# A change to a kernel

A Trainium2 kernel in raw Bass for eight cores. Each change is traced through the code before it is run; then its result is given, and at the end why.

## The inputs

From the reference program:

~~~python
kernel_name = 'mk_adj_ffn_d1_adj_r2_69e2d6'
~~~

The reference program's inputs, by name, type and shape, before any split over the cores:

~~~text
x: float32 [8, 1024, 256]
adj: int32 [8, 1024, 1024]
L0_gnn_attn_w: float32 [3, 512]
L0_gnn_attn_b: float32 [3]
L0_gnn_W1: float32 [3, 256, 1024]
L0_gnn_b1: float32 [3, 1024]
L0_gnn_W2: float32 [3, 1024, 256]
L0_gnn_b2: float32 [3, 256]
L0_gnn_g1: float32 [3, 256]
L0_gnn_beta1: float32 [3, 256]
L0_gnn_g2: float32 [3, 256]
L0_gnn_beta2: float32 [3, 256]
L0_ffn_ln_g: float32 [256]
L0_ffn_ln_b: float32 [256]
L0_ffn_attn_w: float32 [256, 256]
L0_ffn_attn_b: float32 [256]
L0_ffn_gate_w: float32 [8, 256]
L0_ffn_fc1_w: float32 [8, 1024, 256]
L0_ffn_fc1_b: float32 [8, 1024]
L0_ffn_fc2_w: float32 [8, 256, 1024]
L0_ffn_fc2_b: float32 [8, 256]
L0_ffn_next_w: float32 [256, 256]
L0_ffn_next_b: float32 [256]
~~~

## The kernel

This version passes the check below. Parts that the changes do not touch are left out, as marked.

~~~python
from contextlib import ExitStack
import concourse.bass as bass
from concourse import mybir
P = 128
F32 = mybir.dt.float32
BF16 = mybir.dt.bfloat16
F16 = mybir.dt.float16
I32 = mybir.dt.int32
ALU = mybir.AluOpType
ACT = mybir.ActivationFunctionType
CORES = 8
EPS = 1e-5
SLOPE = 0.2
NOT_NBR = 2.0 ** 100
LEAST = -(2.0 ** 120)
W_SCALE, IN_SCALE = 2.0 ** 8, 2.0 ** 4
def adj_ffn_kernel(nc, x, adj, attn_rows, attn_b, w1, w2, bias1, b2_rows, rows, norm_cols, ffn_cols, out_cols,
                   attn_w, next_w, eye, out):
    N, D = x.shape
    NT = N // P
    L = attn_rows.shape[0]
    KD = D // P
    STAGES = w1.shape[0]
    HID = w1.shape[2]
    KH = HID // P
    UR = 4
    U = UR * P
    HALVES = NT // UR
    GNN = L * HALVES
    W_SLOTS = 3
    HID_BUFS = 3
    W_CHUNK, W_BUFS = 1024, 4
    W1_CHUNKS = KD * HID // W_CHUNK
    CHUNKS = 2 * W1_CHUNKS
    assert HALVES == 2 and STAGES == L + HALVES and N == NT * P
    with ExitStack() as ctx:
        def sb(name, shape, dt=F32):
            return ctx.enter_context(nc.sbuf_tensor(name, shape, dt))
        def sem(name):
            return ctx.enter_context(nc.semaphore(name))
        X = sb("X", [P, NT, D + 1])
# ... lines 42 to 51 left out
        row_s = sb("row_s", [P, L, 4, D])
        attn_row = sb("attn_row", [P, L, 2, D])
# ... lines 54 to 56 left out
        ident = sb("ident", [P, P])
# ... lines 58 to 63 left out
        attn_bias = sb("attn_bias", [P, L])
# ... lines 65 to 75 left out
        G = sb("G", [P, NT])
        H = sb("H", [P, NT])
# ... lines 78 to 83 left out
        NORMS = 4
        stats = sb("stats", [P, NORMS, NT, 6])
        mv = sb("mv", [P, NORMS, NT, 2])
        var_e = sb("var_e", [P, NORMS, NT])
        rstd = sb("rstd", [P, NORMS, NT])
        shift = sb("shift", [P, NORMS, NT])
        neg_half = sb("neg_half", [P, NT])
        eps_row = sb("eps_row", [P, NT])
        act_tick = sb("act_tick", [P, 1])
        far_col = sb("far_col", [P, 1])
        prob_words = prob[:, :, :, :].rearrange("p a t u -> p (a t u)")
        adj_in = prob_words.bitcast(I32).rearrange("p (t n) -> p t n", t=NT)
        hid = prob_words[:, 0:KH * U].bitcast(F16).rearrange("p (k i u) -> p k i u", k=KH, i=2)
        late = prob_words[:, NT * U:2 * NT * U].rearrange("p (s d u) -> p s d u", d=KD, u=U)
        xfT, nT, x1T = late[:, 0], late[:, 1], late[:, 2:4]
        nbr_words = nbr[:, :, :].rearrange("p t n -> p (t n)").bitcast(F32).rearrange("p (s t d) -> p s t d", s=2, d=D)
# ... lines 100 to 104 left out
        agg = [ctx.enter_context(nc.psum_tensor(f"agg{i}", [P, 512], F32)) for i in range(UR)]
        ff = [ctx.enter_context(nc.psum_tensor(f"ff{i}", [P, 512], F32)) for i in range(2)]
        work = [ctx.enter_context(nc.psum_tensor(f"work{i}", [P, 512], F32)) for i in range(2)]
# ... lines 108 to 112 left out
        sum_bank = (agg, (ff[0], ff[1], agg[0], agg[1]))
        def nbr_bank(it):
            return (agg[0], agg[1], agg[3], agg[0])[it] if it < UR else work[0]
        x_loaded = [sem(f"x_loaded{i}") for i in range(HALVES)]
        adj_loaded = [sem(f"adj_loaded{i}") for i in range(NT)]
        attn_in = sem("attn_in")
        attn_row_in = sem("attn_row_in")
        rows_in = sem("rows_in")
        consts_in = sem("consts_in")
        chunk_in = [sem(f"chunk_in{i}") for i in range(W_BUFS)]
        xin_loaded = sem("xin_loaded")
        stored = sem("stored")
        ident_ready = sem("ident_ready")
        norm_consts = sem("norm_consts")
        ones_set = sem("ones_set")
        far_set = sem("far_set")
        cols_scaled = sem("cols_scaled")
        b2_added = sem("b2_added")
        nbr_made = sem("nbr_made")
        nbr_ready = sem("nbr_ready")
# ... lines 133 to 137 left out
        START = NORMS
        xn_ready = [sem(f"xn_ready{i}") for i in range(HALVES)]
        s_ready = sem("s_ready")
        s_done = sem("s_done")
        s_copied = sem("s_copied")
        cols_ready = sem("cols_ready")
        guard_ready = sem("guard_ready")
# ... lines 145 to 186 left out
        table_loaded = sem("table_loaded")
# ... lines 188 to 191 left out
        def splits(l):
            return ((0, CHUNKS + W1_CHUNKS), (CHUNKS + W1_CHUNKS, 3 * CHUNKS), (3 * CHUNKS, 4 * CHUNKS),
                    (4 * CHUNKS, STAGES * CHUNKS))[l]
        DVE_MASKS = [((0,) if l == 0 else (UR,), (2, 4, 7) if l == 0 else (3,))[half] for l in range(L) for half in range(HALVES)]
        def masks_before(u, t, by_dve):
            by = lambda v, n: sum((i in DVE_MASKS[v]) == by_dve for i in range(n))
            return sum(by(v, NT) for v in range(u)) + by(u, t + 1)
        OUT_COLS = (((0, U),), ((0, U // 2), (U // 2, U)))
        y_bank = (ff, work)
        next_bank = ((agg[2], agg[3]), (agg[0], agg[1]))
        def rows_of(tensor, t0, n):
            return tensor[t0 * P:(t0 + n) * P, :].rearrange("(t p) d -> p t d", p=P)
        @block.sync
        def _(sp):
            def load_chunk(c):
                s, i = divmod(c, CHUNKS)
                if c >= W_BUFS:
                    sp.wait_ge(w_split, c - W_BUFS + 1)
                if i < W1_CHUNKS:
                    k = W_CHUNK // HID
                    src = w1[s].rearrange("(k p) n -> p k n", p=P)[:, i * k:(i + 1) * k]
                else:
                    k = W_CHUNK // D
                    src = w2[s].rearrange("(k p) n -> p k n", p=P)[:, (i - W1_CHUNKS) * k:(i - W1_CHUNKS + 1) * k]
                sp.dma_start(chunk[:, c % W_BUFS].rearrange("p (k n) -> p k n", k=k), src).then_inc(chunk_in[c % W_BUFS], 16)
            sp.dma_start(X[:, 0:UR, 0:D], rows_of(x, 0, UR)).then_inc(x_loaded[0], 16)
            sp.dma_start(attn_row[:, 0:1], attn_rows[0:1].partition_broadcast(P)).then_inc(attn_row_in, 16)
            sp.dma_start(X[:, UR:NT, 0:D], rows_of(x, UR, UR)).then_inc(x_loaded[1], 16)
            sp.dma_start(ident[:], eye).then_inc(attn_in, 16)
            sp.dma_start(attn_bias[:], attn_b.partition_broadcast(P)).then_inc(attn_in, 16)
            for t in range(NT):
                sp.dma_start(adj_in[:, (t + UR) % NT], adj[t * P:(t + 1) * P, :]).then_inc(adj_loaded[t], 16)
            for dst, src in ((h[:, 0:L], b2_rows.partition_broadcast(P)), (row_s[:], rows.partition_broadcast(P))):
                sp.dma_start(dst, src).then_inc(rows_in, 16)
            for c in range(CHUNKS):
                load_chunk(c)
            for dst, src in ((bias1s[:], bias1), (norm_col[:], norm_cols), (ffn_col[:], ffn_cols), (out_col[:], out_cols),
                             (attn_row[:, 1:L], attn_rows[1:L].partition_broadcast(P)),
                             (attn_ws[:], attn_w.rearrange("(k p) n -> p k n", p=P)),
                             (next_ws[:], next_w.rearrange("(k p) n -> p k n", p=P))):
                sp.dma_start(dst, src).then_inc(consts_in, 16)
            for c in range(CHUNKS, (STAGES - 1) * CHUNKS):
                load_chunk(c)
            sp.wait_ge(guard_ready, GNN)
            sp.dma_start(x_in, rows_of(x, 0, NT)).then_inc(xin_loaded, 16)
            for c in range((STAGES - 1) * CHUNKS, STAGES * CHUNKS):
                load_chunk(c)
            for f in range(HALVES):
                for i, (a, b) in enumerate(OUT_COLS[f]):
                    for n in range(KD):
                        sp.wait_ge(out_ready, (f + i) * KD + n + 1)
                        sp.dma_start(out[n, :, f * U + a:f * U + b], oT[:, f, n, a:b]).then_inc(stored, 16)
            sp.wait_ge(stored, (1 + HALVES) * KD * 16)
        @block.gpsimd
        def _(pool):
            steps = [0]
            def step(ins):
                steps[0] += 1
                ins.then_inc(pool_step, 1)
                pool.wait_ge(pool_step, steps[0])
            def power(kind, a, b, count):
                which = kind % NORMS
                pool.wait_ge(var_ready[kind], count)
                step(pool.tensor_tensor(var_e[:, which, a:b], mv[:, which, a:b, 1], eps_row[:, a:b], ALU.add))
                pool.tensor_tensor(rstd[:, which, a:b], var_e[:, which, a:b], neg_half[:, a:b], ALU.pow)\
                    .then_inc(rstd_ready[kind], 1)
            def own_edge(it):
                pool.wait_ge(nbr_made, it + 1)
                own = nbr[:, it, it * P:(it + 1) * P]
                pool.tensor_tensor(own, own, off_diag[:], ALU.mult).then_inc(nbr_ready, 1)
            def mask(u, t):
                l, half = divmod(u, HALVES)
                if t in DVE_MASKS[u]:
                    return
                if l == 0:
                    pool.wait_ge(nbrt_ready, (half + 1) * UR)
                pool.wait_ge(t_ready, u * NT + t + 1)
                pool.tensor_tensor(prob[:, 1 - half, t], prob[:, 1 - half, t], nbr_t[:, t, half * U:(half + 1) * U], ALU.subtract)\
                    .then_inc(masked, 1)
            def add_b2(u, r):
                l, half = divmod(u, HALVES)
                t = half * UR + r
                pool.wait_ge(turn_done, (u + 1) * KD)
                step(pool.tensor_tensor(h[:, t], h[:, t], row_s[:, l, 0], ALU.mult))
                pool.tensor_tensor(h[:, t], h[:, t], row_s[:, l, 1], ALU.add).then_inc(eb_ready, 1)
            def affine(u, r):
                l, half = divmod(u, HALVES)
                t = half * UR + r
                pool.wait_ge(z_ready, u * UR + r + 1)
                step(pool.tensor_tensor(X[:, t, 0:D], h[:, t], row_s[:, l, 2], ALU.mult))
                pool.tensor_tensor(X[:, t, 0:D], X[:, t, 0:D], row_s[:, l, 3] if l < L - 1 else x_in[:, t], ALU.add)\
                    .then_inc(x_ready, 1)
            pool.memset(neg_half[:], -0.5).then_inc(norm_consts, 1)
            pool.memset(eps_row[:], EPS).then_inc(norm_consts, 1)
            pool.wait_ge(norm_consts, 2)
            power(START, 0, UR, 1)
            pool.wait_ge(attn_in, 2 * 16)
            pool.tensor_copy(ident16[:], ident[:]).then_inc(ident_ready, 1)
            step(pool.tensor_scalar(off_diag[:], ident[:], -1.0, 1.0, ALU.mult, ALU.add))
            power(START, UR, NT, 2)
            for it in range(UR):
                own_edge(it)
            pool.wait_ge(cols_ready, 1)
            for t in range(UR):
                pool.tensor_scalar(X[:, t, 0:D], X[:, t, 0:D], mv[:, 0, t, 0:1], rstd[:, 0, t:t + 1], ALU.subtract, ALU.mult)\
                    .then_inc(xn_ready[0], 1)
            for it in range(UR, UR + 2):
                own_edge(it)
            pool.wait_ge(rows_in, 2 * 16)
            for i in range(L):
                ins = pool.tensor_tensor(row_s[:, i, 1], row_s[:, i, 1], h[:, i], ALU.add)
            ins.then_inc(b2_added, 1)
            own_edge(UR + 2)
            for l in range(L):
                A, B = HALVES * l, HALVES * l + 1
                for t in range(UR if l else 0, NT):
                    mask(A, t)
                    if l == 0 and t == 1:
                        own_edge(UR + 3)
                for t in range(NT):
                    mask(B, t)
                for r in range(UR):
                    power(0, r, r + 1, A * UR + r + 1)
                for r in range(UR):
                    power(0, UR + r, UR + r + 1, B * UR + r + 1)
                    if l == L - 1 and r % 2:
                        pool.wait_ge(xin_loaded, 16)
                        for t in range(UR + 2) if r == 1 else range(UR + 2, NT):
                            step(pool.tensor_tensor(x_in[:, t], x_in[:, t], row_s[:, l, 3], ALU.add))
                if l == 0:
                    pool.wait_ge(b2_added, 1)
                for r in range(UR):
                    add_b2(A, r)
# ... lines 325 to 353 left out
        def _(dve):
# ... lines 355 to 357 left out
            def step(ins):
                steps[0] += 1
                ins.then_inc(dve_step, 1)
                return steps[0]
            def need(n):
                dve.wait_ge(dve_step, n)
            def reduce(in0, in1, op0, op1, start, accum):
                junks[0] += 1
                slot = junks[0] % 2
                if junk_steps[slot]:
                    need(junk_steps[slot])
                n = in0.shape[-1]
                junk_steps[slot] = step(dve.tensor_tensor_reduce(junk[:, slot, 0:n], in0, in1, 1.0, start, op0, op1, accum))
                return junk_steps[slot]
            def ask_rstd(kind, t, src, done=True):
                which = kind % NORMS
                need(step(dve.bn_stats(stats[:, which, t], src)))
                ins = dve.bn_aggr(mv[:, which, t], stats[:, which, t])
                if done:
                    ins.then_inc(var_ready[kind], 1)
            def make_shift(kind, a, b):
                which = kind % NORMS
                dve.scalar_tensor_tensor(shift[:, which, a:b], mv[:, which, a:b, 0], -1.0, rstd[:, which, a:b], ALU.mult, ALU.mult)\
                    .then_inc(shift_ready[kind], 1)
            def normalise(t):
                dve.tensor_scalar(X[:, t, 0:D], X[:, t, 0:D], mv[:, 0, t, 0:1], rstd[:, 0, t:t + 1], ALU.subtract, ALU.mult)\
                    .then_inc(xn_ready[1], 1)
            def columns(l, half):
                a, b = half * UR, (half + 1) * UR
                dve.wait_ge(s_ready, l * NT + b)
                step(dve.tensor_scalar(s8[:, a:b], s_ij[:, a:b, 1], 1.0 - SLOPE, None, ALU.mult))
                step(dve.tensor_scalar(s2[:, a:b], s_ij[:, a:b, 1], SLOPE, None, ALU.mult))
                dve.tensor_scalar(c8[:, a:b], s_ij[:, a:b, 0], attn_bias[:, l:l + 1], 1.0 - SLOPE, ALU.add, ALU.mult)\
                    .then_inc(cols_ready, 1)
            def row_max(l, half, it):
                if l == 0:
                    dve.wait_ge(nbr_ready, it + 1)
                copied = it in LATE_ROWS[l] and (l == 0 or half == 0)
                if copied:
                    dve.wait_ge(s_copied, l + HALVES if l else half + 1)
                dve.wait_ge(s_done, l * HALVES + half + 1)
                s_row = first_s[:, half] if copied else s_bank[half][:, 0:U]
                if half:
                    need(first_max[it])
                n = reduce(s_row, nbr[:, it, half * U:(half + 1) * U], ALU.subtract, ALU.max,
                           u_half[:, 0, it:it + 1] if half else LEAST, u_half[:, half, it:it + 1])
                if not half:
                    first_max[it] = n
            first_max = [0] * NT
            LATE_ROWS = (range(UR, NT), range(UR + 2, NT), range(UR + 2, NT))
            def make_guard(a, b, um, g, h, done):
                c = c8[:, a:b]
                need(steps[0])
                step(dve.scalar_tensor_tensor(g_part[:, a:b], um, -SLOPE, c, ALU.mult, ALU.add))
                need(step(dve.scalar_tensor_tensor(h_part[:, a:b], um, -1.0, c, ALU.mult, ALU.subtract)))
                step(dve.scalar_tensor_tensor(g, um, -1.0, g_part[:, a:b], ALU.mult, ALU.min))
                dve.scalar_tensor_tensor(h, um, -SLOPE, h_part[:, a:b], ALU.mult, ALU.min).then_inc(done, 1)
            def guard(u):
                a, b = u % HALVES * UR, (u % HALVES + 1) * UR
                dve.wait_ge(cols_ready, u + 1)
                make_guard(a, b, u_half[:, 1, a:b], G[:, a:b], H[:, a:b], guard_ready)
                if u >= HALVES and u % HALVES == 0:
                    need(steps[0])
                    dve.tensor_tensor(G_drop[:], G[:, a:b], near_G[:], ALU.subtract).then_inc(drop_ready, 1)
            def guard_near(l):
                dve.wait_ge(cols_ready, l * HALVES + 1)
                make_guard(0, UR, u_half[:, 0, 0:UR], near_G[:], near_H[:], near_guard)
            def scores(u, t):
                l, half = divmod(u, HALVES)
                bank = g_bank[half]
                if l and half == 0 and t < UR:
                    bank = near_g_bank
                    if t == 0:
                        dve.wait_ge(near_bcast, l)
                        dve.wait_ge(near_h_copied, l)
                        dve.wait_ge(cols_ready, l * HALVES + 1)
                elif t == (UR if l and half == 0 else 0):
                    dve.wait_ge(bcast_done, u + 1)
                    dve.wait_ge(h_copied, u + 1)
                    dve.wait_ge(cols_ready, (l + 1) * HALVES if u else 1)
                if u == 0 and t == UR:
                    dve.wait_ge(cols_ready, HALVES)
                dve.scalar_tensor_tensor(prob[:, 1 - half, t], bank[:, 0:U], s8[:, t:t + 1], H_row[:, half], ALU.add, ALU.max)\
                    .then_inc(t_ready, 1)
                if t in DVE_MASKS[u]:
                    if u < HALVES:
                        dve.wait_ge(nbrt_ready, (half + 1) * UR)
                    dve.wait_ge(t_ready, u * NT + t + 1)
                    dve.tensor_tensor(prob[:, 1 - half, t], prob[:, 1 - half, t], nbr_t[:, t, half * U:(half + 1) * U], ALU.subtract)\
                        .then_inc(dve_masked, 1)
            def first_sums(u, rows):
# ... lines 449 to 458 left out
                if u == 0:
                    dve.wait_ge(b2_added, 1)
                sums = [near_sum[:, r] if near else sum_bank[half][r] for r in range(UR)]
                tile = [half * UR + r for r in range(UR)]
# ... lines 463 to 466 left out
                for r in rows:
                    need(done[r])
                    dve.scalar_tensor_tensor(h[:, tile[r]], sums[r][:, 0:D], rden[:, tile[r]:tile[r] + 1], X[:, tile[r], 0:D],
                                             ALU.mult, ALU.add).then_inc(agg_moved, 1)
                for r in rows:
                    dve.wait_ge(agg_moved, u * UR + r + 1)
# ... lines 473 to 476 left out
            def first_shift(u, r):
                dve.wait_ge(rstd_ready[0], u * UR + r + 1)
                t = u % HALVES * UR + r
                make_shift(0, t, t + 1)
            def turned_low(u, d):
                l, half = divmod(u, HALVES)
                dve.wait_ge(hT_high, u * KD + d + 1)
                n = step(dve.scalar_tensor_tensor(hT_rest[:, d], turn_bank[d][:, 0:U], norm_col[:, l, 0, d:d + 1],
                                                  inT[:, half, 0, d], ALU.mult, ALU.subtract))
                need(n)
                dve.tensor_scalar(inT[:, half, 1, d], hT_rest[:, d], norm_col[:, l, 1, d:d + 1], None, ALU.add)\
                    .then_inc(hT_low, 1)
            def hidden_low(u, k):
                dve.wait_ge(hid_high, u * KH + k + 1)
                dve.tensor_tensor(hid[:, k, 1], hid32[:, (u * KH + k) % HID_BUFS], hid[:, k, 0], ALU.subtract).then_inc(hid_low, 1)
            def split_low(c):
                s, i = divmod(c, CHUNKS)
                w, i = divmod(i, W1_CHUNKS)
                a, b = i * W_CHUNK, (i + 1) * W_CHUNK
                high, low = [(w1s, w2s)[w][:, s % W_SLOTS, j].rearrange("p k n -> p (k n)")[:, a:b] for j in range(2)]
                dve.wait_ge(w_high, c + 1)
                dve.scalar_tensor_tensor(low, chunk[:, c % W_BUFS], W_SCALE, high, ALU.mult, ALU.subtract).then_inc(w_split, 1)
            def second_sum(u, r):
                l, half = divmod(u, HALVES)
                t = half * UR + r
                n = u * UR + r + 1
                dve.wait_ge(sums_done, n)
                dve.wait_ge(eb_ready, n)
                dve.scalar_tensor_tensor(h[:, t], ff[r % 2][:, 0:D], 1.0 / W_SCALE, h[:, t], ALU.mult, ALU.add)\
                    .then_inc(ff_moved, 1)
# ... lines 507 to 519 left out
            def second_shift(u, r):
                l, half = divmod(u, HALVES)
                t = half * UR + r
                if l + 1 < L:
                    need(steps[0])
                dve.wait_ge(rstd_ready[1], u * UR + r + 1)
                if l + 1 < L:
                    dve.tensor_scalar(s_ij[:, t], s_mid[:, t], rstd[:, 1, t:t + 1], None, ALU.mult).then_inc(s_ready, 1)
                make_shift(1, t, t + 1)
            def front_stats(f, r):
                dve.wait_ge(x_ready, (GNN - HALVES + f) * UR + r + 1)
                ask_rstd(2, f * UR + r, X[:, f * UR + r, 0:D])
            def front_first(f, r):
                t = f * UR + r
                dve.wait_ge(rstd_ready[2], t + 1)
                dve.tensor_scalar(h[:, t], X[:, t, 0:D], mv[:, 2, t, 0:1], rstd[:, 2, t:t + 1], ALU.subtract, ALU.mult)\
                    .then_inc(n1_ready, 1)
                dve.wait_ge(n1_ready, t + 1)
                ask_rstd(3, t, h[:, t])
            def front_shift(f, r):
                t = f * UR + r
                dve.wait_ge(rstd_ready[3], t + 1)
                make_shift(3, t, t + 1)
            def front_second(f, r):
                t = f * UR + r
                dve.wait_ge(rstd_ready[3], t + 1)
                dve.tensor_scalar(z2[:, t], h[:, t], mv[:, 3, t, 0:1], rstd[:, 3, t:t + 1], ALU.subtract, ALU.mult)\
                    .then_inc(front_ready, 1)
            def attention_out(f):
                for d in range(KD):
                    dve.wait_ge(attn_done, f * KD + d + 1)
                    dve.wait_ge(front_moved, f * 3 * KD + d + 1)
                    n = step(dve.scalar_tensor_tensor(xfT[:, d], work[d][:, 0:U], ffn_col[:, 2, d:d + 1], xfT[:, d],
                                                      ALU.add, ALU.add))
                    need(n)
                    need(step(dve.tensor_scalar(inT[:, f, 0, d], xfT[:, d], IN_SCALE, None, ALU.mult)))
                    dve.scalar_tensor_tensor(inT[:, f, 1, d], xfT[:, d], IN_SCALE, inT[:, f, 0, d], ALU.mult, ALU.subtract)\
                        .then_inc(xa_split, 1)
            def output(f):
                dve.wait_ge(front_moved, (f + 1) * 3 * KD)
                for i, (a, b) in enumerate(OUT_COLS[f]):
                    for n in range(KD):
                        dve.wait_ge(o_gelu, (f + i) * KD + n + 1)
                        dve.tensor_tensor(oT[:, f, n, a:b], oT[:, f, n, a:b], x1T[:, f, n, a:b], ALU.add).then_inc(out_ready, 1)
            def score_rows(part):
                if part == 0:
# ... lines 566 to 570 left out
                if part == 1:
                    for i in range(1, L):
                        for w in range(2):
                            step(dve.tensor_tensor(attn_row[:, i, w], attn_row[:, i, w], row_s[:, i - 1, 2], ALU.mult))
                if part == 2:
                    need(steps[0])
                    step(dve.tensor_reduce(neg_sum[:, 1:L], attn_row[:, 1:L], mybir.AxisListType.X, ALU.add))
                if part == 3:
                    need(steps[0])
                    step(dve.tensor_tensor(attn_bias[:, 1:L], attn_bias[:, 1:L], k_dot[:, 1:L, 1], ALU.add))
                    need(step(dve.tensor_scalar(neg_sum[:, 1:L], neg_sum[:, 1:L], -1.0, None, ALU.mult)))
            def start_dots(w, a, b):
                for t in range(a, b):
                    reduce(X[:, t, 0:D], attn_row[:, 0, w], ALU.mult, ALU.add, 0.0, s_raw[:, t, w:w + 1])
            def start_scores(w, a, b):
                need(steps[0])
                need(step(dve.scalar_tensor_tensor(s_mid[:, a:b, w], mv[:, 0, a:b, 0], neg_sum[:, 0, w:w + 1], s_raw[:, a:b, w],
                                                   ALU.mult, ALU.subtract)))
                dve.wait_ge(rstd_ready[START], HALVES)
                return dve.scalar_tensor_tensor(s_ij[:, a:b, w], s_mid[:, a:b, w], -1.0, rstd[:, 0, a:b], ALU.mult, ALU.mult)
            dve.memset(X[:, :, D:D + 1], 1.0).then_inc(ones_set, 1)
            dve.memset(far_col[:], NOT_NBR).then_inc(far_set, 1)
            for half in range(HALVES):
                tiles = range(half * UR, (half + 1) * UR)
                dve.wait_ge(x_loaded[half], 16)
                for t in tiles:
                    step(dve.bn_stats(stats[:, 0, t], X[:, t, 0:D]))
                need(steps[0])
                for t in tiles:
                    ins = dve.bn_aggr(mv[:, 0, t], stats[:, 0, t])
                ins.then_inc(var_ready[START], 1)
                if half == 0:
                    dve.wait_ge(attn_row_in, 16)
                    step(dve.tensor_reduce(neg_sum[:, 0:1], attn_row[:, 0:1], mybir.AxisListType.X, ALU.add))
                start_dots(1, half * UR, (half + 1) * UR)
            start_scores(1, 0, NT).then_inc(s_ready, NT)
            start_dots(0, 0, UR)
            need(step(start_scores(0, 0, UR)))
            dve.wait_ge(attn_in, 2 * 16)
            columns(0, 0)
            for l in range(L):
                A, B = HALVES * l, HALVES * l + 1
                chunks = iter(range(*splits(l)))
                if l == 0:
                    for it in range(0, UR, 2):
                        for half in range(HALVES):
                            row_max(l, half, it)
                            row_max(l, half, it + 1)
                    guard(A)
                    start_dots(0, UR, NT)
                    scores(A, 0)
                    need(step(start_scores(0, UR, NT)))
                    columns(0, 1)
                    for t in range(1, NT):
                        scores(A, t)
                        if t <= UR:
                            normalise(UR + t - 1)
                            for it in (UR + (t - 1) // 2 * 2, UR + (t - 1) // 2 * 2 + 1):
                                row_max(l, (t - 1) % 2, it)
                        if t == UR:
                            guard(B)
                else:
                    late = LATE_ROWS[l]
                    for it in range(UR):
                        row_max(l, 1, it)
                    guard(A)
                    scores(A, UR - 1)
                    row_max(l, 1, UR)
                    scores(A, UR)
                    row_max(l, 1, UR + 1)
                    scores(A, UR + 1)
                    for it in late:
                        row_max(l, 0, it)
                        if it == late[0]:
                            scores(A, UR + 2)
                        row_max(l, 1, it)
                    guard(B)
                    scores(A, UR + 3)
# ... lines 649 to 751 left out
        @block.scalar
        def _(act):
            tables = [0]
            def table(function):
                if tables[0]:
                    act.wait_ge(table_loaded, tables[0])
                act.activation(act_tick[:], ident[:, 0:1], function).then_inc(table_loaded, 1)
                tables[0] += 1
            def normalise(kind, count, dst, src, t, done):
                which = kind % NORMS
                act.wait_ge(shift_ready[kind], count)
                act.activation(dst, src, ACT.Identity, scale=rstd[:, which, t:t + 1], bias=shift[:, which, t:t + 1])\
                    .then_inc(done, 1)
            def neighbours(it):
                act.wait_ge(adj_loaded[it], 16)
                act.activation(nbr[:, it], adj_in[:, (it + UR) % NT], ACT.Relu, scale=-NOT_NBR, bias=far_col[:, 0:1]).then_inc(nbr_made, 1)
            def neighbours_turned(it):
                act.wait_ge(nbrt_done, it + 1)
                src = nbr_bank(it)[:, :].bitcast(BF16).rearrange("p (t n) -> p t n", n=P)
                act.activation(nbr_t[:, :, it * P:(it + 1) * P], src, ACT.Copy).then_inc(nbrt_ready, 1)
            def copy_s(l, half):
                if l == 0:
                    act.wait_ge(guard_ready, 1)
                else:
                    act.wait_ge(ff_moved, (l * HALVES - 1) * UR + 1)
                act.activation(first_s[:, half], s_bank[half][:, 0:U], ACT.Copy).then_inc(s_copied, 1)
            def copy_h(u):
                act.wait_ge(h_bcast, u + 1)
                if u >= HALVES and u % HALVES == 0:
                    act.wait_ge(t_ready, u * NT + UR)
                act.activation(H_row[:, u % HALVES], h_bank[:, 0:U], ACT.Copy).then_inc(h_copied, 1)
            def copy_near_h(l):
                act.wait_ge(near_h_bcast, l)
                act.activation(H_row[:, 0], near_h_bank[:, 0:U], ACT.Copy).then_inc(near_h_copied, 1)
            def make_factor(l):
                act.wait_ge(drop_ready, l)
                act.activation(factor[:], G_drop[:], ACT.Exp).then_inc(factor_ready, 1)
            def move_near(l, r):
                act.wait_ge(near_agg_done, (l - 1) * UR + r + 1)
                act.activation(near_sum[:, r], agg[r][:, 0:D + 1], ACT.Copy).then_inc(near_moved, 1)
            def exps(u, t):
                by_dve = t in DVE_MASKS[u]
                act.wait_ge(dve_masked if by_dve else masked, masks_before(u, t, by_dve))
                act.activation(prob[:, 1 - u % HALVES, t], prob[:, 1 - u % HALVES, t], ACT.Exp, bias=s2[:, t:t + 1])\
                    .then_inc(probs_ready, 1)
            def first_norm(u, r):
                t = u % HALVES * UR + r
                normalise(0, u * UR + r + 1, h[:, t], h[:, t], t, h_ready)
            def second_norm(u, r):
                t = u % HALVES * UR + r
                normalise(1, u * UR + r + 1, h[:, t], h[:, t], t, z_ready)
            def turned(u):
                l, half = divmod(u, HALVES)
                for d in range(KD):
                    act.wait_ge(turn_done, u * KD + d + 1)
                    act.activation(inT[:, half, 0, d], turn_bank[d][:, 0:U], ACT.Identity,
                                   scale=norm_col[:, l, 0, d:d + 1], bias=norm_col[:, l, 1, d:d + 1]).then_inc(hT_high, 1)
            def gelu(u, k):
                n = u * KH + k
                stage = u // HALVES if u < GNN else L + u - GNN
                act.wait_ge(hid_done, n + 1)
                if n >= HID_BUFS:
                    act.wait_ge(hid_low, n - HID_BUFS + 1)
                act.activation(hid32[:, n % HID_BUFS], work[k % 2][:, 0:U], ACT.Gelu, bias=bias1s[:, stage, k:k + 1],
                               scale=1.0 / (W_SCALE * IN_SCALE)).then_inc(gelu_done, 1)
            def hidden_high(u, k):
                n = u * KH + k
                act.wait_ge(gelu_done, n + 1)
                act.activation(hid[:, k, 0], hid32[:, n % HID_BUFS], ACT.Copy).then_inc(hid_high, 1)
            def hidden(u, k):
                if k == KH - 1:
                    hidden_high(u, k - 1)
                gelu(u, k)
                if 0 < k < KH - 1:
                    hidden_high(u, k - 1)
                if k == KH - 1:
                    hidden_high(u, k)
            def split_high(c):
                s, i = divmod(c, CHUNKS)
                w, i = divmod(i, W1_CHUNKS)
                high = (w1s, w2s)[w][:, s % W_SLOTS, 0].rearrange("p k n -> p (k n)")[:, i * W_CHUNK:(i + 1) * W_CHUNK]
                act.wait_ge(chunk_in[c % W_BUFS], (c // W_BUFS + 1) * 16)
                act.activation(high, chunk[:, c % W_BUFS], ACT.Copy, scale=W_SCALE).then_inc(w_high, 1)
            def front_second(f, r):
                t = f * UR + r
                normalise(3, t + 1, z2[:, t], h[:, t], t, front_ready)
            def front_moves(f, a, b):
                for i in range(a, b):
                    which, d = divmod(i, KD)
                    act.wait_ge(front_done, f * 3 * KD + i + 1)
                    if which == 0:
                        act.activation(xfT[:, d], agg[d][:, 0:U], ACT.Copy).then_inc(front_moved, 1)
                    elif which == 1:
                        act.activation(nT[:, d], agg[2 + d][:, 0:U], ACT.Identity, scale=ffn_col[:, 0, d:d + 1],
                                       bias=ffn_col[:, 1, d:d + 1]).then_inc(front_moved, 1)
                    else:
                        act.activation(x1T[:, f, d], agg[d][:, 0:U], ACT.Copy).then_inc(front_moved, 1)
            def expert_out(f, d, i=0):
                a, b = OUT_COLS[f][i]
                act.wait_ge(sums_done, GNN * UR + (f + i) * KD + d + 1)
                act.activation(yT[:, d, a:b], y_bank[i][d][:, 0:b - a], ACT.Identity, scale=1.0 / W_SCALE, bias=out_col[:, f, d:d + 1])\
                    .then_inc(yT_ready, 1)
            def last_gelu(f, i=0):
                a, b = OUT_COLS[f][i]
                for n in range(KD):
                    act.wait_ge(next_done, (f + i) * KD + n + 1)
                    act.activation(oT[:, f, n, a:b], next_bank[i][n][:, 0:b - a], ACT.Gelu, bias=out_col[:, HALVES, n:n + 1])\
                        .then_inc(o_gelu, 1)
            act.wait_ge(attn_in, 2 * 16)
            table(ACT.Exp)
            act.wait_ge(far_set, 1)
            for it in range(UR):
                neighbours(it)
            for it in range(UR):
                neighbours_turned(it)
            for it in range(2):
                neighbours(UR + it)
            for half in range(HALVES):
                copy_s(0, half)
            for l in range(L):
                A, B = HALVES * l, HALVES * l + 1
                chunks = iter(range(*splits(l)))
                if l:
                    make_factor(l)
                copy_h(A)
# ... lines 877 to 880 left out
                for t in range(UR if l else 0, NT):
                    exps(A, t)
                    if l and t == UR:
                        for r in range(UR):
                            move_near(l, r)
                    if l and UR < t:
                        split_high(next(chunks))
                    if t == (UR, NT - 2, NT - 2)[l]:
                        copy_h(B)
                    if l == 0 and t < 2:
                        neighbours(UR + 2 + t)
                    if l == 0 and t < UR - 1:
                        neighbours_turned(UR + 1 + t)
                for t in range(NT):
                    exps(B, t)
                    if l == 0 and t % 2:
                        split_high(next(chunks))
# ... lines 898 to 964 left out
        def _(pe):
            def turn_neighbours(it):
                pe.wait_ge(nbr_ready, it + 1)
                if it == UR - 1 or it > UR:
                    pe.wait_ge(nbrt_ready, it if it > UR else 1)
                bank = nbr_bank(it)[:, :].bitcast(BF16)
                for t in range(NT):
                    ins = pe.transpose(bank[:, t * P:(t + 1) * P], nbr[:, it, t * P:(t + 1) * P], ident16[:])
                ins.then_inc(nbrt_done, 1)
            def s_rows(l, half):
                for r in range(UR):
                    t = half * UR + r
                    pe.wait_ge(s_ready, l * NT + t + 1)
                    ins = pe.transpose(s_bank[half][:, r * P:(r + 1) * P], s_ij[:, t, 1:2].to_broadcast([P, P]), ident[:])
                ins.then_inc(s_done, 1)
            def broadcast(u):
                half = u % HALVES
                pe.wait_ge(guard_ready, u + 1)
                if half:
                    pe.wait_ge(h_copied, u)
                    if u == 1:
                        pe.wait_ge(nbrt_ready, NT)
                for bank, col, done in ((h_bank, H, h_bcast), (g_bank[half], G, bcast_done)):
                    for r in range(UR):
                        t = half * UR + r
                        ins = pe.transpose(bank[:, r * P:(r + 1) * P], col[:, t:t + 1].to_broadcast([P, P]), ident[:])
                    ins.then_inc(done, 1)
            def broadcast_near(l):
                pe.wait_ge(near_guard, l)
                pe.wait_ge(hT_low, l * HALVES * KD)
                pe.wait_ge(gelu_done, l * HALVES * KH)
                for bank, col, done in ((near_h_bank, near_H, near_h_bcast), (near_g_bank, near_G, near_bcast)):
                    for r in range(UR):
                        ins = pe.transpose(bank[:, r * P:(r + 1) * P], col[:, r:r + 1].to_broadcast([P, P]), ident[:])
                    ins.then_inc(done, 1)
            def aggregate(u, r, t):
# ... lines 1001 to 1004 left out
                        pe.wait_ge(xn_ready[t // UR], t % UR + 1)
                        pe.wait_ge(ones_set, 1)
                    else:
                        pe.wait_ge(x_ready, (l - 1) * NT + t + 1)
                near = l and half == 0
                if half == t == 0 and agg[r] is s_bank[0]:
                    pe.wait_ge(s_copied, l + HALVES if l else 1)
                if near and t == UR:
                    pe.wait_ge(near_moved, (l - 1) * UR + r + 1)
                if t == 0 and half == 0 and l:
                    pe.wait_ge(hT_low, u * KD)
                if t == 0 and half and r >= 2:
                    pe.wait_ge(agg_moved, (u - 1) * UR + r - 1)
                ins = pe.matmul(sum_bank[half][r][:, 0:D + 1], prob[:, 1 - half, t, r * P:(r + 1) * P], X[:, t, :],
                                start=(t == 0 or bool(near) and t == UR),
                                stop=(t == NT - 1 or bool(near) and t == UR - 1))
                if near and t == UR - 1:
                    ins.then_inc(near_agg_done, 1)
# ... lines 1023 to 1037 left out
            PARTS = ((0, 0), (1, 0), (0, 1))
# ... lines 1039 to 1055 left out
            FIRST_TWO = ((0, 0, KH - 2), (1, 0, KH - 4), (0, KH - 2, KH), (1, KH - 4, KH))
# ... lines 1057 to 1074 left out
            def front_turn(f, a, b):
                pe.wait_ge(front_ready, (f + 1) * UR)
                for i in range(a, b):
                    which, d = divmod(i, KD)
                    if which == 2:
                        pe.wait_ge(front_moved, f * 3 * KD + d + 1)
                    for r in range(UR):
                        t = f * UR + r
                        src = (h[:, t], z2[:, t], X[:, t, 0:D])[which]
                        ins = pe.transpose(agg[d + 2 * (which == 1)][:, r * P:(r + 1) * P], src[:, d * P:(d + 1) * P], ident[:])
                    ins.then_inc(front_done, 1)
            def attention(f):
                pe.wait_ge(gelu_done, (GNN + f) * KH)
                for d in range(KD):
                    for c in range(KD):
                        pe.wait_ge(front_moved, f * 3 * KD + KD + c + 1)
                        ins = pe.matmul(work[d][:, 0:U], attn_ws[:, c, d * P:(d + 1) * P], nT[:, c], start=(c == 0), stop=(c == KD - 1))
                    ins.then_inc(attn_done, 1)
# ... lines 1093 to 1112 left out
            def last_product(f, i=0):
                a, b = OUT_COLS[f][i]
                for c in range(KD):
                    pe.wait_ge(yT_ready, (f + i) * KD + c + 1)
                    for n in range(KD):
                        if f and c == 0 and i == 0:
                            pe.wait_ge(o_gelu, n + 1)
                        ins = pe.matmul(next_bank[i][n][:, 0:b - a], next_ws[:, c, n * P:(n + 1) * P], yT[:, c, a:b],
                                        start=(c == 0), stop=(c == KD - 1))
                        if c == KD - 1:
                            ins.then_inc(next_done, 1)
            pe.wait_ge(attn_in, 2 * 16)
            for half in range(HALVES):
                s_rows(0, half)
            pe.wait_ge(ident_ready, 1)
            for it in range(UR):
                turn_neighbours(it)
            for l in range(L):
                A, B = HALVES * l, HALVES * l + 1
# ... lines 1132 to 1135 left out
                for t in range(NT):
                    for r in range(UR):
                        aggregate(A, r, t)
                    if l and t == 0:
                        s_rows(l, 1)
                    if l and t == 2:
                        broadcast(A)
                    if l == 0 and t < 2:
                        turn_neighbours(UR + 2 + t)
                    if t == (UR - 1, NT - 3, NT - 3)[l]:
                        broadcast(B)
                for pair in ((0, 1), (2, 3)):
                    for t in range(NT):
                        for r in pair:
                            aggregate(B, r, t)
                        if pair[0] and t == NT - 4:
# ... lines 1152 to 1192 left out
def kernel(**inputs):
# ... lines 1194 to 1197 left out
    B, N, D = a["x"].shape
    E = a["L0_ffn_fc1_w"].shape[0]
    L = a["L0_gnn_W1"].shape[0]
    HALVES = 2
    def columns(v):
        return np.swapaxes(v.reshape(*v.shape[:-1], v.shape[-1] // P, P), -1, -2)
# ... lines 1204 to 1230 left out
    args = [nc.dram_tensor(f"in_{k}", maps[0][k].shape, mybir.dt.from_np(maps[0][k].dtype), kind="ExternalInput").ap() for k in order]
    out = nc.dram_tensor("out", (D // P, P, N), F32, kind="ExternalOutput").ap()
# ... lines 1233 to 1236 left out
~~~

## The check

Each version is built for the chip and then run in the instruction-level simulator with its race detector on. The run must end, and the outputs must be finite and agree with the reference within bounds. A version can fail by a data race, a semaphore race, a deadlock, NaN or inf, wrong values, a read of memory that it has not written, or a refusal by the build. The simulator fills memory that was never written with NaN and refuses most reads of bytes that still belong to an earlier tile.

## Change 1, to the kernel above

~~~diff
--- before.py
+++ after.py
@@ -90,6 +90,7 @@
         neg_half = sb("neg_half", [P, NT])
         eps_row = sb("eps_row", [P, NT])
         act_tick = sb("act_tick", [P, 1])
+        tick_in = sb("tick_in", [P, 1])
         far_col = sb("far_col", [P, 1])
         prob_words = prob[:, :, :, :].rearrange("p a t u -> p (a t u)")
         adj_in = prob_words.bitcast(I32).rearrange("p (t n) -> p t n", t=NT)
@@ -116,6 +117,7 @@
         x_loaded = [sem(f"x_loaded{i}") for i in range(HALVES)]
         adj_loaded = [sem(f"adj_loaded{i}") for i in range(NT)]
         attn_in = sem("attn_in")
+        ident_in = sem("ident_in")
         attn_row_in = sem("attn_row_in")
         rows_in = sem("rows_in")
         consts_in = sem("consts_in")
@@ -214,11 +216,8 @@
                     k = W_CHUNK // D
                     src = w2[s].rearrange("(k p) n -> p k n", p=P)[:, (i - W1_CHUNKS) * k:(i - W1_CHUNKS + 1) * k]
                 sp.dma_start(chunk[:, c % W_BUFS].rearrange("p (k n) -> p k n", k=k), src).then_inc(chunk_in[c % W_BUFS], 16)
-            sp.dma_start(X[:, 0:UR, 0:D], rows_of(x, 0, UR)).then_inc(x_loaded[0], 16)
-            sp.dma_start(attn_row[:, 0:1], attn_rows[0:1].partition_broadcast(P)).then_inc(attn_row_in, 16)
-            sp.dma_start(X[:, UR:NT, 0:D], rows_of(x, UR, UR)).then_inc(x_loaded[1], 16)
-            sp.dma_start(ident[:], eye).then_inc(attn_in, 16)
-            sp.dma_start(attn_bias[:], attn_b.partition_broadcast(P)).then_inc(attn_in, 16)
+            for half in range(HALVES):
+                sp.dma_start(X[:, half * UR:(half + 1) * UR, 0:D], rows_of(x, half * UR, UR)).then_inc(x_loaded[half], 16)
             for t in range(NT):
                 sp.dma_start(adj_in[:, (t + UR) % NT], adj[t * P:(t + 1) * P, :]).then_inc(adj_loaded[t], 16)
             for dst, src in ((h[:, 0:L], b2_rows.partition_broadcast(P)), (row_s[:], rows.partition_broadcast(P))):
@@ -285,7 +284,7 @@
             pool.memset(eps_row[:], EPS).then_inc(norm_consts, 1)
             pool.wait_ge(norm_consts, 2)
             power(START, 0, UR, 1)
-            pool.wait_ge(attn_in, 2 * 16)
+            pool.wait_ge(ident_in, 16)
             pool.tensor_copy(ident16[:], ident[:]).then_inc(ident_ready, 1)
             step(pool.tensor_scalar(off_diag[:], ident[:], -1.0, 1.0, ALU.mult, ALU.add))
             power(START, UR, NT, 2)
@@ -295,19 +294,17 @@
             for t in range(UR):
                 pool.tensor_scalar(X[:, t, 0:D], X[:, t, 0:D], mv[:, 0, t, 0:1], rstd[:, 0, t:t + 1], ALU.subtract, ALU.mult)\
                     .then_inc(xn_ready[0], 1)
-            for it in range(UR, UR + 2):
+            for it in range(UR, NT):
                 own_edge(it)
-            pool.wait_ge(rows_in, 2 * 16)
-            for i in range(L):
-                ins = pool.tensor_tensor(row_s[:, i, 1], row_s[:, i, 1], h[:, i], ALU.add)
-            ins.then_inc(b2_added, 1)
-            own_edge(UR + 2)
             for l in range(L):
                 A, B = HALVES * l, HALVES * l + 1
                 for t in range(UR if l else 0, NT):
                     mask(A, t)
-                    if l == 0 and t == 1:
-                        own_edge(UR + 3)
+                if l == 0:
+                    pool.wait_ge(rows_in, 2 * 16)
+                    for i in range(L):
+                        ins = pool.tensor_tensor(row_s[:, i, 1], row_s[:, i, 1], h[:, i], ALU.add)
+                    ins.then_inc(b2_added, 1)
                 for t in range(NT):
                     mask(B, t)
                 for r in range(UR):
@@ -392,9 +389,9 @@
             def row_max(l, half, it):
                 if l == 0:
                     dve.wait_ge(nbr_ready, it + 1)
-                copied = it in LATE_ROWS[l] and (l == 0 or half == 0)
+                copied = it in LATE_ROWS[l] and half == 0
                 if copied:
-                    dve.wait_ge(s_copied, l + HALVES if l else half + 1)
+                    dve.wait_ge(s_copied, l + 1)
                 dve.wait_ge(s_done, l * HALVES + half + 1)
                 s_row = first_s[:, half] if copied else s_bank[half][:, 0:U]
                 if half:
@@ -405,6 +402,7 @@
                     first_max[it] = n
             first_max = [0] * NT
             LATE_ROWS = (range(UR, NT), range(UR + 2, NT), range(UR + 2, NT))
+            LATER_MAX = ((), ((0, 4),), ((0, 5),), ((1, 4),), ((1, 5),), ((0, 6), (0, 7)), ((1, 6), (1, 7)), ())
             def make_guard(a, b, um, g, h, done):
                 c = c8[:, a:b]
                 need(steps[0])
@@ -590,6 +588,7 @@
                 return dve.scalar_tensor_tensor(s_ij[:, a:b, w], s_mid[:, a:b, w], -1.0, rstd[:, 0, a:b], ALU.mult, ALU.mult)
             dve.memset(X[:, :, D:D + 1], 1.0).then_inc(ones_set, 1)
             dve.memset(far_col[:], NOT_NBR).then_inc(far_set, 1)
+            dve.memset(tick_in[:], 0.0).then_inc(far_set, 1)
             for half in range(HALVES):
                 tiles = range(half * UR, (half + 1) * UR)
                 dve.wait_ge(x_loaded[half], 16)
@@ -606,7 +605,7 @@
             start_scores(1, 0, NT).then_inc(s_ready, NT)
             start_dots(0, 0, UR)
             need(step(start_scores(0, 0, UR)))
-            dve.wait_ge(attn_in, 2 * 16)
+            dve.wait_ge(attn_in, 16)
             columns(0, 0)
             for l in range(L):
                 A, B = HALVES * l, HALVES * l + 1
@@ -625,9 +624,9 @@
                         scores(A, t)
                         if t <= UR:
                             normalise(UR + t - 1)
-                            for it in (UR + (t - 1) // 2 * 2, UR + (t - 1) // 2 * 2 + 1):
-                                row_max(l, (t - 1) % 2, it)
-                        if t == UR:
+                        for half, it in LATER_MAX[t]:
+                            row_max(l, half, it)
+                        if t == UR + 2:
                             guard(B)
                 else:
                     late = LATE_ROWS[l]
@@ -755,7 +754,7 @@
             def table(function):
                 if tables[0]:
                     act.wait_ge(table_loaded, tables[0])
-                act.activation(act_tick[:], ident[:, 0:1], function).then_inc(table_loaded, 1)
+                act.activation(act_tick[:], tick_in[:], function).then_inc(table_loaded, 1)
                 tables[0] += 1
             def normalise(kind, count, dst, src, t, done):
                 which = kind % NORMS
@@ -857,17 +856,18 @@
                     act.wait_ge(next_done, (f + i) * KD + n + 1)
                     act.activation(oT[:, f, n, a:b], next_bank[i][n][:, 0:b - a], ACT.Gelu, bias=out_col[:, HALVES, n:n + 1])\
                         .then_inc(o_gelu, 1)
-            act.wait_ge(attn_in, 2 * 16)
+            act.dma_start(attn_row[:, 0:1], attn_rows[0:1].partition_broadcast(P)).then_inc(attn_row_in, 16)
+            act.dma_start(ident[:], eye).then_inc(ident_in, 16)
+            act.dma_start(attn_bias[:], attn_b.partition_broadcast(P)).then_inc(attn_in, 16)
+            act.wait_ge(far_set, 2)
             table(ACT.Exp)
-            act.wait_ge(far_set, 1)
             for it in range(UR):
                 neighbours(it)
             for it in range(UR):
                 neighbours_turned(it)
-            for it in range(2):
-                neighbours(UR + it)
-            for half in range(HALVES):
-                copy_s(0, half)
+            for it in range(UR, NT):
+                neighbours(it)
+            copy_s(0, 0)
             for l in range(L):
                 A, B = HALVES * l, HALVES * l + 1
                 chunks = iter(range(*splits(l)))
@@ -885,10 +885,8 @@
                             move_near(l, r)
                     if l and UR < t:
                         split_high(next(chunks))
-                    if t == (UR, NT - 2, NT - 2)[l]:
+                    if t == (NT - 1, NT - 2, NT - 2)[l]:
                         copy_h(B)
-                    if l == 0 and t < 2:
-                        neighbours(UR + 2 + t)
                     if l == 0 and t < UR - 1:
                         neighbours_turned(UR + 1 + t)
                 for t in range(NT):
@@ -1008,7 +1006,7 @@
                         pe.wait_ge(x_ready, (l - 1) * NT + t + 1)
                 near = l and half == 0
                 if half == t == 0 and agg[r] is s_bank[0]:
-                    pe.wait_ge(s_copied, l + HALVES if l else 1)
+                    pe.wait_ge(s_copied, l + 1)
                 if near and t == UR:
                     pe.wait_ge(near_moved, (l - 1) * UR + r + 1)
                 if t == 0 and half == 0 and l:
@@ -1121,7 +1119,7 @@
                                         start=(c == 0), stop=(c == KD - 1))
                         if c == KD - 1:
                             ins.then_inc(next_done, 1)
-            pe.wait_ge(attn_in, 2 * 16)
+            pe.wait_ge(ident_in, 16)
             for half in range(HALVES):
                 s_rows(0, half)
             pe.wait_ge(ident_ready, 1)
@@ -1142,7 +1140,7 @@
                         broadcast(A)
                     if l == 0 and t < 2:
                         turn_neighbours(UR + 2 + t)
-                    if t == (UR - 1, NT - 3, NT - 3)[l]:
+                    if t == (NT - 2, NT - 3, NT - 3)[l]:
                         broadcast(B)
                 for pair in ((0, 1), (2, 3)):
                     for t in range(NT):
~~~

### Trace

1. The diff, hunk by hunk:
- `tick_in` [P, 1] in SBUF and semaphore `ident_in` are new.
- SP issues only the two X loads. `attn_row`, `ident` and `attn_bias` move to the ACT queue, on `attn_row_in`, `ident_in` and `attn_in` (now 16).
- Pool waits `ident_in`, does `own_edge` 4..7 in one run, and adds b2 after the masks of unit A.
- `row_max`: only half 0 reads the copy, at `s_copied` l+1. The order comes from `LATER_MAX`, and `guard(B)` is at t=6.
- `far_set` gets a second increment. DVE waits `attn_in` 16.
- ACT: `table` reads `tick_in`; `neighbours` 4..7 run in one block; one `copy_s(0, 0)`; `copy_h(B)` at t=7 for l=0.
- PE: `s_copied` l+1 in `aggregate`, `ident_in` 16 at the start, `broadcast(B)` at t=6.

2. Who writes each moved operand? `ident` is written by one DMA with +16. PE waits `ident_in, 16` before `s_rows`, and Pool waits for it before `ident16`. ACT no longer reads it: `act.activation(act_tick[:], tick_in[:], function)` reads bytes set by `dve.memset(tick_in[:], 0.0)`, and ACT waits `far_set, 2`. Both increments come from DVE memsets and the only printed wait needs the full 2, so it covers `far_col` too. `attn_bias` is the only DMA on `attn_in`; DVE waits 16 before `columns(0, 0)`. `attn_row[:, 0:1]` keeps its wait at 16. One DMA per semaphore means that 16 says all data landed, as the Trainium skill's page "DMA: Bandwidth & Descriptors" states. It also lists plain DMAs as legal on ACT. The extra SBUF is one column.

3. Does `s_copied` still count out? Layer 0 gives 1. The old constants l+HALVES = 3, 4 with two copies in layer 0 imply one copy per later layer, so the totals are now 2 and 3, which equal l+1. For l=0 `aggregate` waits 1. In `row_max` only half 0 waits, for 1. `copy_s(0, 0)` needs `guard_ready` 1, and DVE issues `guard(A)` before any row 4..7. No cycle here.

4. Does `LATER_MAX` cover all rows? t=1:(0,4); 2:(0,5); 3:(1,4); 4:(1,5); 5:(0,6),(0,7); 6:(1,6),(1,7); 0 and 7 empty. That is eight calls, half 0 before half 1 for each row, so `need(first_max[it])` has a real step. At t=6 the calls precede `guard(B)`, whose `need(steps[0])` waits for the last. The index stays within 0..7.

5. Half 1 of rows 4..7 now reads `s_bank[1]` in PSUM instead of `first_s[:, 1]`. Can PE overwrite it first? The bank assignment (lines 108 to 112) is left out. Printed uses bound it. In layers 1 and 2, `row_max(l, 1, ...)` already reads this bank during unit A after `scores(A, UR)` has read `g_bank[0]` and waited `h_copied`. `s_bank[1]` is therefore neither `g_bank[0]` nor `h_bank`. It is not an `agg` bank, because `s_rows(l, 1)` is issued after `aggregate(A, r, 0)` opened all four.

6. `work[0]` remains, since `nbr_bank` puts tiles 4..7 there. If `s_bank[1]` were `work[0]`, the passing kernel would have had to order `turn_neighbours(4)` after `copy_s(0, 1)`. `turn_neighbours` waits only on `nbr_ready` and `nbrt_ready`. Tiles 4 and 5 are turned outside the printed loop (which turns `UR + 2 + t`), so in the left-out lines before the first `aggregate`, ahead of its `s_copied` wait. An unprinted wait for `s_copied` 2 there would have needed a change, and the diff shows none. The evidence points to a bank other than `work[0]`, though the deciding line is not printed.

7. Could `s_bank[1]` be `g_bank[1]`, or a bank of unit B's sums? `broadcast(B)` waits `guard_ready` 2, which follows every `row_max`. `aggregate(B, r, 0)` needs probabilities from `scores(B, 0)`, issued on DVE after `guard(B)` and behind `bcast_done` 2. Both overwrites come after the last read.

8. Does the later `broadcast(B)` close a cycle? DVE: `scores(A, 6)`, then rows 6 and 7 of half 1, then `guard(B)`. PE: `aggregate(A, r, 6)` needs `exps(A, 6)`, then `broadcast(B)` needs `guard_ready` 2, `h_copied` 1 and `nbrt_ready` 8. ACT: turned 5, 6, 7 follow exps 0, 1, 2, so 8 is reached early given turned 4 in the left-out lines. ACT runs `exps(A, 7)` and then `copy_h(B)`, which needs `h_bcast` 2. `scores(A, 7)` follows `guard(B)` on DVE without waiting for PE. `scores(B, 0)` waits `h_copied` 2. Every arrow points forward.

9. Can `own_edge` 4..7 ahead of the masks hang Pool? It needs `nbr_made` 8. ACT reaches `neighbours(7)` after `neighbours_turned(3)`, which needs PE `turn_neighbours(3)`, `nbr_ready` 4 and `nbrt_ready` 1. Pool gave `nbr_ready` 4 before waiting for `cols_ready` 1. That last wait needs DVE `columns(0, 0)`, hence `s_ready` and `attn_in`, neither from ACT compute. DVE `row_max(0, 0, 4)` waits `nbr_ready` 5, which needs no score from DVE.

10. `adj_in` aliases `prob`: slot s covers `prob` rows 2s and 2s+1 of the flat 16. Tiles 0..3 sit in slots 4..7, which is `prob[:, 1]`, written by `scores(A, t)`; DVE has seen `nbr_ready` 4 by then. Tiles 4..7 sit in slots 0..3, which is `prob[:, 0]`, written by `scores(B, t)`; `row_max(0, 0, 7)` waited `nbr_ready` 8. `own_edge` follows `nbr_made`, so ACT's reads are complete in both cases.

11. Does the b2 add still come before its users? Pool waits `rows_in` 32, reads `h[:, 0:L]` and increments `b2_added` after the masks of A. The first overwrite of `h`, in `first_sums` (partly left out), is guarded by `if u == 0: dve.wait_ge(b2_added, 1)`. Pool's `add_b2` comes after its own wait for it. Masks of A need only DVE scores, ahead of the first sums. `score_rows` prints only components 2 of `row_s` and not component 1; its part 0 is left out.

12. Is `first_s[:, 0]` rewritten too early in layer 1? `copy_s(1, 0)` waits `ff_moved` 5, a DVE increment far behind layer 0's row maxima.

13. Weighing: counts, order and aliasing close on printed lines. The riskiest new access is the direct `s_bank[1]` read for rows 4..7. `broadcast(B)`'s `pe.wait_ge(guard_ready, u + 1)` and the dependence of unit B on it close its later side; the unprinted bank choice leaves some doubt. The forecast is a pass.

Verdict before the run: it passes the check (chance of passing: 88 in 100).

### Result

The version passed the check. It also gave the right result on a Trainium2 chip.

## Why change 1 passed

A near version produced NaN or inf:

~~~text
NonfiniteError: dt.float32@far_col_set:[[1, 128], [1, 1]]_acted has 128 nonfinite elements, 100%
~~~

From that version to this one:

~~~diff
--- before.py
+++ after.py
@@ -91,4 +91,5 @@
         eps_row = sb("eps_row", [P, NT])
         act_tick = sb("act_tick", [P, 1])
+        tick_in = sb("tick_in", [P, 1])
         far_col = sb("far_col", [P, 1])
         prob_words = prob[:, :, :, :].rearrange("p a t u -> p (a t u)")
@@ -588,4 +589,5 @@
             dve.memset(X[:, :, D:D + 1], 1.0).then_inc(ones_set, 1)
             dve.memset(far_col[:], NOT_NBR).then_inc(far_set, 1)
+            dve.memset(tick_in[:], 0.0).then_inc(far_set, 1)
             for half in range(HALVES):
                 tiles = range(half * UR, (half + 1) * UR)
@@ -753,5 +755,5 @@
                 if tables[0]:
                     act.wait_ge(table_loaded, tables[0])
-                act.activation(act_tick[:], far_col[:], function).then_inc(table_loaded, 1)
+                act.activation(act_tick[:], tick_in[:], function).then_inc(table_loaded, 1)
                 tables[0] += 1
             def normalise(kind, count, dst, src, t, done):
@@ -858,5 +860,5 @@
             act.dma_start(ident[:], eye).then_inc(ident_in, 16)
             act.dma_start(attn_bias[:], attn_b.partition_broadcast(P)).then_inc(attn_in, 16)
-            act.wait_ge(far_set, 1)
+            act.wait_ge(far_set, 2)
             table(ACT.Exp)
             for it in range(UR):
~~~

The message shows that the simulator rejects a nonfinite result of an activation as well as a nonfinite output, here the scratch result that `table` uses only to load an activation table. `table(ACT.Exp)` takes an operand whose content matters.

In the near version that operand was `far_col`, filled by `dve.memset(far_col[:], NOT_NBR)`, so Exp received 2^100. The input 2^100 is itself a finite fp32 value, but its exponential is far above the largest one, so the result is inf in all 128 partitions of the [P, 1] tile. The message names exactly this: the tensor is `far_col_set..._acted`, with 128 nonfinite elements, 100%. The order was sound there, since `act.wait_ge(far_set, 1)` covered the one memset. The value was wrong.

Here `tick_in` is set by `dve.memset(tick_in[:], 0.0)`, and the activation reads `tick_in[:]`, so Exp gives 1. `act.wait_ge(far_set, 2)` can be met only when both memsets have finished, so neither `tick_in` nor the `far_col` bias of `neighbours` is read early. The old kernel read `ident[:, 0:1]` after `attn_in` 32.

The moved row maxima hold as well: eight `LATER_MAX` calls precede `guard(B)`, and `broadcast(B)` waits for `guard_ready` 2. Whether the near version's inf would disturb a chip run was not run; `act_tick` has no printed reader.

The trace in hindsight. Two sentences are false as written, though the verdict does not rest on them. Step 1 says that SP issues only the two X loads, but SP still issues the adjacency, `rows_in`, constant and weight-chunk loads. Step 11 says that the masks of A need only DVE scores, but in layer 0 `mask` also has `pool.wait_ge(nbrt_ready, (half + 1) * UR)`, which is 4 for unit A; `neighbours_turned(0)` to `neighbours_turned(3)` supply it on ACT before any `exps`, so no cycle closes. Step 2 covered the place where the near version failed: it quoted both the 0.0 memset and `far_set` 2. It tested who writes `tick_in` and when, but never evaluated Exp of the content, so the value risk closed without being named. Recounts agree: `s_copied` reaches 1, 2, 3; `LATER_MAX` holds eight calls; `ff_moved` waits for 5; adjacency slots 4 to 7 cover `prob[:, 1]`. Steps 5 to 7 inferred the banks, because the assignment of `s_bank` is left out. Step 6 also argued from the absence of a hunk. Step 8 took the turn of tile 4 from left-out lines, and step 11 left part 0 of `score_rows` open. The pass settles these for the simulator; the chip run gave the right result too.

To carry over. When a table-loading activation changes its input tile, check the value in that tile against the function as well as its writer and wait: a constant such as 2^100 is harmless as a bias but gives inf under Exp.
